# Top-k innermost layout for the router's one-hot pair tables, and relaxed start-up ordering of the first expert pass

A Trainium2 kernel in raw Bass, reviewed for correctness before it was run.

## The reference

~~~python
import numpy as np
import jax
import jax.numpy as jnp
def _softmax(x, axis=-1):
    return jax.nn.softmax(x, axis=axis)
def _gelu(x):
    return jax.nn.gelu(x, approximate=True)
def _silu(x):
    return jax.nn.silu(x)
def _sigmoid(x):
    return jax.nn.sigmoid(x)
def _layernorm(x, axis=-1, eps=1e-05):
    m = jnp.mean(x, axis=axis, keepdims=True)
    v = jnp.var(x, axis=axis, keepdims=True)
    return (x - m) / jnp.sqrt(v + eps)
def _scatter_add(tgt, idx, src, axis=0):
    return tgt.at[idx].add(src)
def _segment_sum(src, seg, n):
    return jax.ops.segment_sum(src, seg, n)
kernel_name = 'mk_macaron_d1_jaxref_r4_c3013c'
def setup_inputs(seed: int=0):
    np.random.seed(seed)
    _w = jnp.asarray
    def _L0_attn_setup():
        import jax, jax.numpy as jnp
        import numpy as np
        B, L, D, N, K = (4, 1024, 256, 64, 3)
        EPS = 1e-06
        def _ssm(x, win, wout, logA, Bp, Cp, logdt):
            dt = jnp.exp(logdt)
            A = -jnp.exp(logA)
            Abar = jnp.exp(A * dt)
            denom = jnp.where(jnp.abs(A) < EPS, jnp.ones_like(A), A)
            frac = jnp.where(jnp.abs(A) < EPS, dt, (Abar - 1.0) / denom)
            Bbar = frac * Bp
            u = jnp.einsum('bld,nd->bln', x, win)
            h0 = jnp.zeros((x.shape[0], win.shape[0]), x.dtype)
            def step(h, ut):
                h = h * Abar + ut * Bbar
                return (h, h * Cp)
            _, ys = jax.lax.scan(step, h0, jnp.swapaxes(u, 0, 1))
            y = jnp.swapaxes(ys, 0, 1)
            return jnp.einsum('bln,dn->bld', y, wout)
        key = jax.random.key(seed)
        ks = jax.random.split(key, 24)
        f32 = jnp.float32
        inp = {'T': jax.random.normal(ks[0], (B, L, D), f32), 'norm_scale': jnp.ones((D,), f32), 'in_w': jax.random.normal(ks[1], (2 * D, D), f32) * (1.0 / np.sqrt(D)), 'in_b': jnp.zeros((2 * D,), f32), 'dw_w': jax.random.normal(ks[2], (D, 1, K), f32) * (1.0 / np.sqrt(K)), 'dw_b': jnp.zeros((D,), f32), 'pw_w': jax.random.normal(ks[3], (D, D), f32) * (1.0 / np.sqrt(D)), 'pw_b': jnp.zeros((D,), f32), 'f_win': jax.random.normal(ks[4], (N, D), f32) * (1.0 / np.sqrt(D)), 'f_wout': jax.random.normal(ks[5], (D, N), f32) * (1.0 / np.sqrt(N)), 'f_logA': jax.random.normal(ks[6], (N,), f32) * 0.02, 'f_B': jax.random.normal(ks[7], (N,), f32) * 0.02, 'f_C': jax.random.normal(ks[8], (N,), f32) * 0.02, 'f_logdt': jnp.array(0.0, f32), 'b_win': jax.random.normal(ks[9], (N, D), f32) * (1.0 / np.sqrt(D)), 'b_wout': jax.random.normal(ks[10], (D, N), f32) * (1.0 / np.sqrt(N)), 'b_logA': jax.random.normal(ks[11], (N,), f32) * 0.02, 'b_B': jax.random.normal(ks[12], (N,), f32) * 0.02, 'b_C': jax.random.normal(ks[13], (N,), f32) * 0.02, 'b_logdt': jnp.array(0.0, f32), 'out_w': jax.random.normal(ks[14], (D, D), f32) * (1.0 / np.sqrt(D)), 'out_b': jnp.zeros((D,), f32)}
        return inp
    _L0_attn_in = _L0_attn_setup()
    def _L0_ffn_setup():
        import jax, jax.numpy as jnp
        import numpy as np
        B, S, H, I, E, K = (2, 512, 256, 512, 8, 2)
        key = jax.random.key(seed)
        k1, k2, k3, k4, k5 = jax.random.split(key, 5)
        scale_h = 1.0 / np.sqrt(H)
        scale_i = 1.0 / np.sqrt(I)
        return {'x': jax.random.normal(k1, (B, S, H), dtype=jnp.float32), 'Wg': jax.random.normal(k2, (H, E), dtype=jnp.float32) * scale_h, 'W11': jax.random.normal(k3, (E, H, I), dtype=jnp.float32) * scale_h, 'W12': jax.random.normal(k4, (E, H, I), dtype=jnp.float32) * scale_h, 'W2': jax.random.normal(k5, (E, I, H), dtype=jnp.float32) * scale_i}
    _L0_ffn_in = _L0_ffn_setup()
    _d = {'L0_attn_T': _L0_attn_in['T'], 'L0_attn_norm_scale': _L0_attn_in['norm_scale'], 'L0_attn_in_w': _L0_attn_in['in_w'], 'L0_attn_in_b': _L0_attn_in['in_b'], 'L0_attn_dw_w': _L0_attn_in['dw_w'], 'L0_attn_dw_b': _L0_attn_in['dw_b'], 'L0_attn_pw_w': _L0_attn_in['pw_w'], 'L0_attn_pw_b': _L0_attn_in['pw_b'], 'L0_attn_f_win': _L0_attn_in['f_win'], 'L0_attn_f_wout': _L0_attn_in['f_wout'], 'L0_attn_f_logA': _L0_attn_in['f_logA'], 'L0_attn_f_B': _L0_attn_in['f_B'], 'L0_attn_f_C': _L0_attn_in['f_C'], 'L0_attn_f_logdt': _L0_attn_in['f_logdt'], 'L0_attn_b_win': _L0_attn_in['b_win'], 'L0_attn_b_wout': _L0_attn_in['b_wout'], 'L0_attn_b_logA': _L0_attn_in['b_logA'], 'L0_attn_b_B': _L0_attn_in['b_B'], 'L0_attn_b_C': _L0_attn_in['b_C'], 'L0_attn_b_logdt': _L0_attn_in['b_logdt'], 'L0_attn_out_w': _L0_attn_in['out_w'], 'L0_attn_out_b': _L0_attn_in['out_b'], 'L0_ffn_Wg': _L0_ffn_in['Wg'], 'L0_ffn_W11': _L0_ffn_in['W11'], 'L0_ffn_W12': _L0_ffn_in['W12'], 'L0_ffn_W2': _L0_ffn_in['W2']}
    _x0 = _d['L0_attn_T']
    _d['L0_attn_T'] = jax.random.normal(jax.random.fold_in(jax.random.key(seed), 1), (1, 4096, 256), dtype=_x0.dtype)
    del _x0
    return _d
def reference(L0_attn_T, L0_attn_norm_scale, L0_attn_in_w, L0_attn_in_b, L0_attn_dw_w, L0_attn_dw_b, L0_attn_pw_w, L0_attn_pw_b, L0_attn_f_win, L0_attn_f_wout, L0_attn_f_logA, L0_attn_f_B, L0_attn_f_C, L0_attn_f_logdt, L0_attn_b_win, L0_attn_b_wout, L0_attn_b_logA, L0_attn_b_B, L0_attn_b_C, L0_attn_b_logdt, L0_attn_out_w, L0_attn_out_b, L0_ffn_Wg, L0_ffn_W11, L0_ffn_W12, L0_ffn_W2):
    def _L0_attn_ref(T, norm_scale, in_w, in_b, dw_w, dw_b, pw_w, pw_b, f_win, f_wout, f_logA, f_B, f_C, f_logdt, b_win, b_wout, b_logA, b_B, b_C, b_logdt, out_w, out_b):
        import jax, jax.numpy as jnp
        import numpy as np
        B, L, D, N, K = (4, 1024, 256, 64, 3)
        EPS = 1e-06
        def _ssm(x, win, wout, logA, Bp, Cp, logdt):
            dt = jnp.exp(logdt)
            A = -jnp.exp(logA)
            Abar = jnp.exp(A * dt)
            denom = jnp.where(jnp.abs(A) < EPS, jnp.ones_like(A), A)
            frac = jnp.where(jnp.abs(A) < EPS, dt, (Abar - 1.0) / denom)
            Bbar = frac * Bp
            u = jnp.einsum('bld,nd->bln', x, win)
            h0 = jnp.zeros((x.shape[0], win.shape[0]), x.dtype)
            def step(h, ut):
                h = h * Abar + ut * Bbar
                return (h, h * Cp)
            _, ys = jax.lax.scan(step, h0, jnp.swapaxes(u, 0, 1))
            y = jnp.swapaxes(ys, 0, 1)
            return jnp.einsum('bln,dn->bld', y, wout)
        rms = jnp.sqrt(jnp.mean(T * T, axis=-1, keepdims=True) + EPS)
        Tn = T / rms * norm_scale
        xz = Tn @ in_w.T + in_b
        x, z = jnp.split(xz, 2, axis=-1)
        gate = jax.nn.sigmoid(z)
        xc = jnp.swapaxes(x, 1, 2)
        xc = jax.lax.conv_general_dilated(xc, dw_w, window_strides=(1,), padding=[(K // 2, K // 2)], dimension_numbers=('NCH', 'OIH', 'NCH'), feature_group_count=D)
        xc = xc + dw_b[None, :, None]
        xc = jnp.einsum('bdl,ed->bel', xc, pw_w) + pw_b[None, :, None]
        x_conv = jnp.swapaxes(xc, 1, 2)
        y_f = _ssm(x_conv, f_win, f_wout, f_logA, f_B, f_C, f_logdt)
        y_b = _ssm(jnp.flip(x_conv, axis=1), b_win, b_wout, b_logA, b_B, b_C, b_logdt)
        y_b = jnp.flip(y_b, axis=1)
        y = (y_f + y_b) * gate
        y = y @ out_w.T + out_b
        return T + y
    def _L0_ffn_ref(x, Wg, W11, W12, W2):
        import jax, jax.numpy as jnp
        import numpy as np
        B, S, H, I, E, K = (2, 512, 256, 512, 8, 2)
        gate_scores = jax.nn.softmax(x @ Wg, axis=-1)
        topk_scores, topk_idx = jax.lax.top_k(gate_scores, K)
        topk_scores = topk_scores / (topk_scores.sum(-1, keepdims=True) + 1e-08)
        gate = jnp.einsum('bsh,ehi->bsei', x, W11)
        value = jnp.einsum('bsh,ehi->bsei', x, W12)
        fused = gate * jax.nn.sigmoid(gate) * value
        expert_out = jnp.einsum('bsei,eih->bseh', fused, W2)
        gathered = jnp.take_along_axis(expert_out, topk_idx[..., None], axis=2)
        out = jnp.sum(topk_scores[..., None] * gathered, axis=2)
        return out
    x = L0_attn_T
    x = x + 0.5 * _L0_ffn_ref(_layernorm(x, axis=-1), L0_ffn_Wg, L0_ffn_W11, L0_ffn_W12, L0_ffn_W2)
    x = x + _L0_attn_ref(_layernorm(x, axis=-1), L0_attn_norm_scale, L0_attn_in_w, L0_attn_in_b, L0_attn_dw_w, L0_attn_dw_b, L0_attn_pw_w, L0_attn_pw_b, L0_attn_f_win, L0_attn_f_wout, L0_attn_f_logA, L0_attn_f_B, L0_attn_f_C, L0_attn_f_logdt, L0_attn_b_win, L0_attn_b_wout, L0_attn_b_logA, L0_attn_b_B, L0_attn_b_C, L0_attn_b_logdt, L0_attn_out_w, L0_attn_out_b)
    x = x + 0.5 * _L0_ffn_ref(_layernorm(x, axis=-1), L0_ffn_Wg, L0_ffn_W11, L0_ffn_W12, L0_ffn_W2)
    return x
_drawn_inputs = setup_inputs
def setup_inputs(seed=0):
    import zlib
    import numpy as np
    out = dict(_drawn_inputs(seed))
    spreads = {'L0_attn_norm_scale': (1.0, 0.2),
     'L0_attn_in_b': (0.0, 0.1),
     'L0_attn_dw_b': (0.0, 0.1),
     'L0_attn_pw_b': (0.0, 0.1),
     'L0_attn_out_b': (0.0, 0.1)}
    factors = {}
    for name, (base, spread) in spreads.items():
        noise = np.random.default_rng([zlib.crc32(name.encode()), seed]).standard_normal(out[name].shape)
        drawn = base * np.exp(spread * noise) if base else spread * noise
        out[name] = jnp.asarray(drawn.astype(out[name].dtype))
    for name, factor in factors.items():
        out[name] = (out[name] * factor).astype(out[name].dtype)
    return out
~~~

## The kernel before

This version passed the check below.

Parts that the change does not touch are left out, as marked.

~~~python
from contextlib import ExitStack
import concourse.bass as bass
from concourse import mybir
F32 = mybir.dt.float32
F32R = mybir.dt.float32r
I32 = mybir.dt.int32
U32 = mybir.dt.uint32
BF16 = mybir.dt.bfloat16
ALU = mybir.AluOpType
ACT = mybir.ActivationFunctionType
AX = mybir.AxisListType
P = 128
L, D = 4096, 256
E, I, TOPK = 8, 512, 2
N = 64
DC, IC = D // P, I // P
NT = L // P
G = 4
CH = G * P
NCH = NT // G
ET = L * TOPK // P + E - 1
NQ = NT * TOPK
QB = 16
NQB = NQ // QB
ROWS = L + P
XG = 4
LN_EPS, RMS_EPS, SUM_EPS, A_EPS = 1e-5, 1e-6, 1e-8, 1e-6
C_NS, C_INB, C_DWW, C_DWB, C_PWB, C_LOGA, C_B, C_C, C_LOGDT = 0, 2, 6, 12, 14, 16, 17, 18, 19
NCOLS = 20
def build(nc, x, wg, w11, w12, w2, in_x, in_gate, pw, wint, woutt, out_wt, out_b, cols, out):
    ctx = ExitStack()
    with ctx:
        def sb(name, shape, dt=F32):
            return ctx.enter_context(nc.sbuf_tensor(name, shape, dt))
        def sem(name):
            return ctx.enter_context(nc.semaphore(name))
        xn_dram = nc.dram_tensor("xn_rows", [ROWS, D], F32, kind="Internal").ap()
        x1_dram = nc.dram_tensor("x1_rows", [ROWS, D], F32, kind="Internal").ap()
        gates_dram = nc.dram_tensor("gate_rows", [P * NT, E], F32, kind="Internal").ap()
        w11_lo_dram = nc.dram_tensor("w11_lo_rows", [P, E * DC * I], F32, kind="Internal").ap()
        w12_lo_dram = nc.dram_tensor("w12_lo_rows", [P, E * DC * I], F32, kind="Internal").ap()
        w2_lo_dram = nc.dram_tensor("w2_lo_rows", [P, E * IC * D], F32, kind="Internal").ap()
        w11_hi = sb("w11_hi", [P, E * DC, I], F32R)
        w12_hi = sb("w12_hi", [P, E * DC, I], F32R)
        with nc.sbuf_tensor("x_all", [P, NT, D], F32) as x_all:
# ... lines 46 to 66 left out
        ABAR, BBAR, UB, EXPA, DT, AA, ADT, DEN, RDEN, FRAC, ONE, UALL = range(12)
        with nc.sbuf_tensor("seq", [P, DC, L + 8], F32) as seq, nc.sbuf_tensor("gate", [P, DC, L], F32) as gate:
# ... lines 69 to 74 left out
        with nc.sbuf_tensor("states", [P, 2, CH], F32) as states:
# ... lines 76 to 78 left out
        with nc.sbuf_tensor("work", [P, 7168], F32) as work:
# ... lines 80 to 102 left out
        fence, table = sb("fence", [P, 1]), sb("table", [P, 1])
        def part(at, *shape):
            n = 1
            for s in shape:
                n *= s
            v = work[:, at:at + n]
            if len(shape) == 2:
                v = v.rearrange("p (a b) -> p a b", b=shape[1])
            if len(shape) == 3:
                v = v.rearrange("p (a b c) -> p a b c", b=shape[1], c=shape[2])
            return v
        xin = [part(b * 1024, G, D) for b in range(2)]
# ... lines 115 to 117 left out
        W = CH + 2
        xt1_hi = [lo2_place[:, b * DC * W:(b + 1) * DC * W].rearrange("p (c l) -> p c l", l=W) for b in range(2)]
        half1 = lo_place[:, L + 8:2 * (L + 8)]
        xt1_lo = [half1[:, at:at + DC * W].rearrange("p (c l) -> p c l", l=W) for at in (2048, 2048 + DC * W)]
        m_hi, m_lo = (half1[:, at:at + 3 * DC * P].rearrange("p (k c n) -> p k c n", k=3, c=DC) for at in (0, 3 * DC * P))
        gate_hi = ft_hi[1].rearrange("p c k -> p (c k)").rearrange("p (c n) -> p c n", c=DC)
        gate_lo = half1[:, 6 * DC * P:6 * DC * P + DC * D].rearrange("p (c n) -> p c n", c=DC)
        tap_w = seq[:, 1, 2048:2048 + 3 * DC * P].rearrange("p (k c n) -> p k c n", k=3, c=DC)
        t_rows, x2 = ([seq[:, 1, at + b * 1024:at + (b + 1) * 1024].rearrange("p (t d) -> p t d", d=D) for b in range(2)] for at in (0, 2048))
        def part16(at, *shape):
            n = 1
            for k in shape:
                n *= k
            v = work[:, at:at + n // 2].bitcast(BF16)
            if len(shape) == 2:
                v = v.rearrange("p (a b) -> p a b", b=shape[1])
            if len(shape) == 3:
                v = v.rearrange("p (a b c) -> p a b c", b=shape[1], c=shape[2])
            return v
        place_row = part16(0, P, QB)
        vals = part(1024, NT, E)
        top_e = part(1280, NT, E).bitcast(U32)
        onehot = part16(1536, TOPK, E, NT)
        chosen = part16(1792, E * NT)
        upto = part16(1920, E * NT)
        slot, shifted = part(1920, NQ), part(1920 + NQ, NQ)
        tile_q, place_q = part16(2048, NQ), part16(2080, NQ)
        small = part(2112, 48)
        sums = part(2304, 4 * NT)
        at_e = part(2160, E * NT)
        picked = part(2416, TOPK, NT, E)
        pair_tile = [part16(at, 2, ET, QB) for at in (5344, 2160)]
        pair_place = [part16(at, P, QB) for at in (3296, 4320)]
        tile_row = part16(6480, ET, QB)
        behind, ones = part16(6144, P), part16(6208, P)
        seg = part16(6272, E, NT)
        past_end, past_ends = part(1024, ET, E - 1), part(1024 + ET * (E - 1), ET)
        pw_sb = part(6144, DC, D)
        wint_sb = part(6656, DC, P)
        woutt_sb = part(6912, D)
        zeros = states[:, 0, 0:D]
        w2_piece = [a[:, h, :] for a in (in_sb, states) for h in range(2)]
        iota_i = xg[2][:, 0:P].bitcast(I32)
        bank = [ctx.enter_context(nc.psum_tensor(f"bank{k}", [P, 512], F32)) for k in range(8)]
        ps_t = bank[0:2]
        ps_p = bank[2:6]
        ps_l = bank[6]
        ps_u = bank[7]
        ps_x, ps_f = bank[0], bank[1]
        ps_t1, ps_u1 = [bank[0:2], [bank[3], bank[6]]], [bank[7], bank[2]]
        ps_g, ps_v = bank[2:4], bank[4:6]
        s_cols, s_setw, s_wg, s_attw = (sem(n) for n in ("s_cols", "s_setw", "s_wg", "s_attw"))
        s_w2 = [sem(f"s_w2_{b}") for b in range(4)]
        w2_hi_ready, w2_lo_pool, w2_lo_dve, w2_lo_in = sem("w2_hi_ready"), sem("w2_lo_pool"), sem("w2_lo_dve"), sem("w2_lo_in")
        w2_lo_out = [sem(f"w2_lo_out{b}") for b in range(4)]
        tap_ready, m_done, m_step, m_ready, lo_step, xlo_ready = (sem(n) for n in ("tap_ready", "m_done", "m_step", "m_ready", "lo_step", "xlo_ready"))
        pool_const, const_ready = sem("pool_const"), sem("const_ready")
# ... lines 175 to 178 left out
        hi11_ready, hi12_ready, lo11_ready, lo12_ready, lo_out, lo_in, xt_step = (sem(n) for n in ("hi11_ready", "hi12_ready", "lo11_ready", "lo12_ready", "lo_out", "lo_in", "xt_step"))
        x1_out = sem("x1_out")
        x_in = [sem(f"x_in{b}") for b in range(2)]
        x_out = [sem(f"x_out{b}") for b in range(2)]
# ... lines 183 to 200 left out
        RS = 33
        GATHERS = [(ET - p + XG - 1) // XG for p in range(XG)]
        W2_PIECES = E * IC // 2
        W2_POOL = W2_PIECES - 4
        @block.sync
        def _(sp):
# ... lines 207 to 233 left out
            for k in range(W2_PIECES):
                if k < W2_POOL:
                    sp.wait_ge(w2_lo_pool, k + 1)
                else:
                    sp.wait_ge(w2_lo_dve, k - W2_POOL + 1)
                sp.dma_start(w2_lo_dram[:, k * 2 * D:(k + 1) * 2 * D], w2_piece[k % 4]).then_inc(w2_lo_out[k % 4], 16)
                if k == 3:
                    load_w2(3)
            sp.dma_start(x1_dram[0:L, :].rearrange("(p t) d -> p (t d)", p=P), x.rearrange("(p t) d -> p (t d)", p=P)).then_inc(x1_out, 16)
            for b in range(4):
                sp.wait_ge(w2_lo_out[b], 16 * (W2_PIECES // 4))
            sp.dma_start(inx_sb, in_x.rearrange("(c p) n -> p c n", p=P)).then_inc(s_attw, 16)
            sp.dma_start(ing_sb, in_gate.rearrange("(c p) n -> p c n", p=P)).then_inc(s_attw, 16)
            sp.dma_start(outw_sb[:], out_wt.rearrange("(c p) n -> p c n", p=P)).then_inc(s_attw, 16)
            sp.dma_start(outb_sb[:], out_b.to_broadcast([P, D])).then_inc(s_attw, 16)
            def load_w2_lo(r, e, b):
                n = e * 16 + E * 16 * r
# ... lines 251 to 318 left out
        def _(pool):
            step = 0
            def link(ins):
                nonlocal step
                step += 1
                ins.then_inc(pool_const, 1)
                pool.wait_ge(pool_const, step)
            nc.gpsimd.memset(zeros, 0.0)
            nc.gpsimd.memset(neg_half[:], -0.5)
# ... lines 328 to 330 left out
            nc.gpsimd.affine_select(out=ident[:], in_=ident[:], compare_op=ALU.not_equal, fill=1.0, base=0,
                                    pattern=[[-1, P]], channel_multiplier=1)
            nc.gpsimd.iota(e_row[:], pattern=[[1, E]], base=0, channel_multiplier=0, allow_small_or_imprecise_dtypes=True)
            nc.gpsimd.iota(pad_id[:], pattern=[[1, 1]], base=L + 1, channel_multiplier=1, allow_small_or_imprecise_dtypes=True)
            nc.gpsimd.iota(p_plus_1[:], pattern=[[1, 1]], base=1, channel_multiplier=1, allow_small_or_imprecise_dtypes=True)
            nc.gpsimd.iota(tile_of_q[:], pattern=[[1, NT], [0, TOPK]], base=0, channel_multiplier=0,
                           allow_small_or_imprecise_dtypes=True).then_inc(const_ready, 1)
            def rsqrt_ln(k, b):
                pool.wait_ge(mv_ready, k + 1)
                nc.gpsimd.tensor_tensor(vars_[:, b, 0, :], mv[:, b, :, 1], ln_eps[:], ALU.add).then_inc(rstd_step, 1)
                pool.wait_ge(rstd_step, k + 1)
                nc.gpsimd.tensor_tensor(rstd[:, b, 0, :], vars_[:, b, 0, :], neg_half[:], ALU.pow).then_inc(rstd_ready, 1)
            def rsqrt_rms(i, b):
                k = i + NCH
                pool.wait_ge(mv_ready, k + 1)
                nc.gpsimd.tensor_copy(x1_mean[:, bass.ds(i * G, G)], mv[:, b, :, 0])
                nc.gpsimd.tensor_tensor(vars_[:, b, 0, :], mv[:, b, :, 1], ln_eps[:], ALU.add).then_inc(kept, 1)
                nc.gpsimd.tensor_scalar(vars_[:, b, 1, :], mv[:, b, :, 1], 1.0 + RMS_EPS, LN_EPS * RMS_EPS, ALU.mult, ALU.add).then_inc(rstd_step, 1)
                pool.wait_ge(rstd_step, k + 1)
                nc.gpsimd.tensor_tensor(rstd[:, b, 1, :], vars_[:, b, 1, :], neg_half[:], ALU.pow).then_inc(rstd_ready, 1)
                pool.wait_ge(kept, i * 2 + 1)
                nc.gpsimd.tensor_tensor(x1_rstd[:, bass.ds(i * G, G)], vars_[:, b, 0, :], neg_half[:], ALU.pow).then_inc(kept, 1)
            def residual(i, m, b):
                pool.wait_ge(t_ready, i + 1)
                if not isinstance(m, int):
                    pool.wait_ge(x_out[b], m * 16)
                    pool.wait_ge(norm_ready, i + (2 * NCH - 1))
                nc.gpsimd.tensor_tensor(x2[b], xin[b], t_rows[b], ALU.add).then_inc(res_step, 1)
                pool.wait_ge(res_step, i + 1)
                nc.gpsimd.tensor_tensor(x2[b], x2[b], outb_sb[:].unsqueeze(1).to_broadcast([P, G, D]), ALU.add).then_inc(res_ready, 1)
            def route_consts(r):
                if r == 0:
                    pool.wait_ge(wct_ready, 1)
                else:
                    pool.wait_ge(o_done, NCH)
                nc.gpsimd.memset(ones, 1.0)
                nc.gpsimd.memset(behind, -1.0)
                link(nc.gpsimd.memset(seg, 1.0))
                nc.gpsimd.memset(seg[:, :, 0], 0.0)
                nc.gpsimd.affine_select(out=behind, in_=behind, compare_op=ALU.is_ge, fill=0.0, base=0,
                                        pattern=[[-1, P]], channel_multiplier=1).then_inc(route_const, 1)
                nc.gpsimd.iota(place_row, pattern=[[-1, P], [0, QB]], base=0, channel_multiplier=0, allow_small_or_imprecise_dtypes=True)
                nc.gpsimd.iota(tile_row, pattern=[[1, ET], [0, QB]], base=0, channel_multiplier=0,
                               allow_small_or_imprecise_dtypes=True).then_inc(route_const, 1)
            def experts(r):
                base = r * ET
                def gather(t):
                    if t >= XG:
                        pool.wait_ge(xg_tr, t + (base + 1 - XG))
                    nc.gpsimd.indirect_dma_start(xg[t % XG], None, xn_dram,
                                                 bass.IndirectOffsetOnAxis(ap=idx_i[:, t:t + 1], axis=0)).then_inc(xg_in[t % XG], 16)
                def gather_gates(t):
                    nc.gpsimd.indirect_dma_start(gates_in[:, t % XG * E:(t % XG + 1) * E], None, gates_dram,
                                                 bass.IndirectOffsetOnAxis(ap=idx_g[:, t:t + 1], axis=0)).then_inc(gates_here[t % XG], 16)
                def scatter(t):
                    pool.wait_ge(ye_ready, t + (base + 1))
                    if t + base > 0:
                        pool.wait_ge(added, 16 * (t + base))
                    nc.gpsimd.indirect_dma_start(x1_dram if r == 0 else out, bass.IndirectOffsetOnAxis(ap=idx_i[:, t:t + 1], axis=0), yb[t % 2], None,
                                                 compute_op=ALU.add).then_inc(added, 16)
                pool.wait_ge(slots_ready, r + 1)
                for b in range(2):
                    pool.wait_ge(xn_out[b], 16 * (NCH // 2) * (r + 1))
                pool.wait_ge(pads_out, 48)
                if r == 0:
                    pool.wait_ge(x1_out, 16)
                else:
                    for b in range(2):
                        pool.wait_ge(x_out[b], 16 * (NCH // 2))
                for t in range(XG):
                    gather(t)
                pool.wait_ge(gates_out, 16 * (r + 1))
                for t in range(XG):
                    gather_gates(t)
                for t in range(ET):
                    if t + XG < ET:
                        gather(t + XG)
                    if t >= 3:
                        scatter(t - 3)
                        if t + 1 >= XG and t + 1 < ET:
                            gather_gates(t + 1)
                for t in range(ET - 3, ET):
                    scatter(t)
            def low_part(e):
                k = slice(e * DC, (e + 1) * DC)
                pool.wait_ge(hi12_ready, e + 1)
                nc.gpsimd.tensor_tensor(w12_lo[:, k, :], w12_raw[:, k, :], w12_hi[:, k, :].bitcast(F32), ALU.subtract).then_inc(lo12_ready, 1)
            def low_w2(k):
                pool.wait_ge(w2_hi_ready, k + 1)
                nc.gpsimd.tensor_tensor(w2_piece[k % 4], w2_piece[k % 4], w2_hi[:, 2 * k:2 * k + 2, :].bitcast(F32).rearrange("p c d -> p (c d)"),
                                        ALU.subtract).then_inc(w2_lo_pool, 1)
            for k in range(NCH):
                rsqrt_ln(k, k % 2)
                if k >= 4:
                    low_part(k - 4)
            route_consts(0)
            for e in range(NCH - 4, NCH - 2):
# ... lines 428 to 434 left out
            experts(0)
            with pool.Fori(0, NCH // 2) as j:
                for b in range(2):
                    rsqrt_rms(j * 2 + b, b)
            pool.wait_ge(s_attw, 64)
            for b in range(2):
                residual(b, 0, b)
            with pool.Fori(0, NCH // 2 - 1) as j:
                for b in range(2):
                    rsqrt_ln(j * 2 + (b + 2 * NCH), b)
# ... lines 445 to 450 left out
        def _(act):
# ... lines 452 to 462 left out
            def logits_out(n, c):
                act.wait_ge(logits_done, n + 1)
                nc.scalar.activation(logits[:, bass.ds(c * G, G), :].rearrange("p t e -> p (t e)"), ps_l[:, 0:G * E], ACT.Copy).then_inc(logits_copied, 1)
            def load_table(function):
                nc.scalar.activation(table[:], ssm[:, ONE:ONE + 1], function)
            def split_w2(pieces):
                for k in pieces:
                    b, m = k % 4, k // 4
                    act.wait_ge(s_w2[m], 16)
                    if m == 0:
                        act.wait_ge(pads_out, 48)
                    else:
                        act.wait_ge(w2_lo_out[b], m * 16)
                    split_w2_piece(k, b)
            def split_w2_piece(k, b):
# ... lines 478 to 632 left out
        def _(dve):
            def chain(sem_, start):
                at = [start]
                def link(ins, wait=True):
                    at[0] += 1
                    ins.then_inc(sem_, 1)
                    if wait:
                        dve.wait_ge(sem_, at[0])
                return link, at
            v = lambda k: ssm[:, k:k + 1]
            def ssm_vectors():
                link, at = chain(ssm_step, 0)
                dve.wait_ge(const_ready, 1)
                dve.wait_ge(ssm_exp, 2)
# ... lines 647 to 656 left out
            def rows_of(b):
                return lambda t: xin[b][:, t, :]
            def ln_stats(k, b, src):
                for t in range(G):
# ... lines 661 to 672 left out
            def router(r):
                dve.wait_ge(logits_copied, NCH * (r + 1))
                for b in range(2):
                    dve.wait_ge(xn_out[b], 16 * (NCH // 2) * (r + 1))
                    if r == 1:
                        dve.wait_ge(x_out[b], 16 * (NCH // 2))
                link, at = chain(route_step, r * RS)
                lg = logits[:]
                by_k = lambda a: a.rearrange("p t k -> p k t")
                flat = lambda a: a.rearrange("p t e -> p (t e)")
                for t in range(NT):
                    last = nc.vector.max(vals[:, t, :], lg[:, t, :])
# ... lines 685 to 687 left out
                link(last)
                link(nc.vector.tensor_tensor(onehot, by_k(top_e.bitcast(I32)[:, :, 0:TOPK]).unsqueeze(2).to_broadcast([P, TOPK, E, NT]),
                                             e_row[:].unsqueeze(1).unsqueeze(3).to_broadcast([P, TOPK, E, NT]), ALU.is_equal))
                of_k = [onehot[:, k].rearrange("p e t -> p (e t)") for k in range(TOPK)]
                link(nc.vector.tensor_tensor(chosen, of_k[0], of_k[1], ALU.add))
                dve.wait_ge(route_const, 2 * r + 1)
                nc.vector.tensor_tensor_scan(upto, seg.rearrange("p e t -> p (e t)"), chosen, 0.0, ALU.mult, ALU.add).then_inc(counts_ready, 1)
                nc.vector.tensor_tensor(lg, lg, vals[:, :, 0:1].to_broadcast([P, NT, E]), ALU.subtract).then_inc(below_max, 1)
                shift, shifted_sum, tiles, first, ends = (small[:, at_:at_ + E] for at_ in (0, 8, 17, 25, 33))
                one = ssm[:, ONE:ONE + 1].to_broadcast([P, E])
                up_to_tile = float(3 * 2 ** 29)
                link(nc.vector.memset(small[:, 16:17], 0.0))
                dve.wait_ge(ranks_done, r + 1)
                rank_ps, cnt = ps_u[:, 0:NT * E], ps_u[:, NT * E:NT * E + E]
                link(nc.vector.tensor_scalar(shift, cnt, P / 2 - 0.5, up_to_tile, ALU.add, ALU.add))
                link(nc.vector.tensor_scalar(tiles, shift, -up_to_tile, float(P), ALU.add, ALU.max))
                link(nc.vector.tensor_tensor_scan(first, one, small[:, 16:16 + E], 0.0, ALU.mult, ALU.add))
                link(nc.vector.tensor_tensor(at_e.rearrange("p (e t) -> p e t", e=E), rank_ps.rearrange("p (e t) -> p e t", e=E),
                                             first.unsqueeze(2).to_broadcast([P, E, NT]), ALU.add))
                link(nc.vector.tensor_tensor(picked, onehot.rearrange("p k e t -> p k t e"),
                                             at_e.rearrange("p (e t) -> p t e", e=E).unsqueeze(1).to_broadcast([P, TOPK, NT, E]), ALU.mult))
                link(nc.vector.reduce_sum(by_k(slot.rearrange("p (t k) -> p t k", k=TOPK)), picked, AX.X))
                link(nc.vector.tensor_scalar(shifted, slot, 0.5 - P / 2, up_to_tile, ALU.add, ALU.add))
                nc.vector.tensor_scalar(tile_q, shifted, -up_to_tile, 1.0 / P, ALU.add, ALU.mult)
                link(nc.vector.scalar_tensor_tensor(place_q, shifted, -up_to_tile, slot, ALU.add, ALU.subtract))
                dve.wait_ge(route_const, 2 * r + 2)
                for g in range(NQB):
                    b = g % 2
                    q = slice(g * QB, (g + 1) * QB)
                    across = lambda a, n: a[:, q].unsqueeze(1).to_broadcast([P, n, QB])
                    if g >= 2:
                        dve.wait_ge(inv_used, r * (NQB - 1) + g - 1)
                    here, of_tile = pair_tile[b][:, 0], pair_tile[b][:, 1]
                    link(nc.vector.tensor_tensor(here, tile_row, across(tile_q, ET), ALU.is_equal))
                    nc.vector.tensor_tensor(pair_place[b], place_row, across(place_q, P), ALU.is_equal)
                    link(nc.vector.tensor_tensor(of_tile, here, across(tile_of_q[:], ET), ALU.mult))
                    nc.vector.tensor_scalar(here, here, p_plus_1[:], None, ALU.mult).then_inc(oh_ready, 1)
                link(nc.vector.tensor_tensor_scan(ends, one, tiles, 0.0, ALU.mult, ALU.add))
                link(nc.vector.tensor_scalar(ends, ends, 1.0 / P, None, ALU.mult))
                link(nc.vector.tensor_tensor(past_end, tile_row[:, :, 0:1].to_broadcast([P, ET, E - 1]),
                                             ends[:, 0:E - 1].unsqueeze(1).to_broadcast([P, ET, E - 1]), ALU.is_ge))
                dve.wait_ge(inv_done, r + 1)
                inv_p, inv_t = ps_l[:, 0:ET], ps_l[:, ET:2 * ET]
                pad, token = at_e[:, 0:ET], at_e[:, ET:2 * ET]
                nc.vector.tensor_scalar(pad, inv_p, 0.0, pad_id[:], ALU.is_equal, ALU.mult)
                link(nc.vector.tensor_copy(token, inv_t))
                link(nc.vector.scalar_tensor_tensor(token, token, float(P), inv_p, ALU.mult, ALU.add))
                nc.vector.scalar_tensor_tensor(idx_i[:], token, -1.0, pad, ALU.add, ALU.add).then_inc(slots_ready, 1)
                link(nc.vector.reduce_sum(past_ends, past_end, AX.X))
                nc.vector.tensor_copy(tile_ends[:], ends)
                nc.vector.tensor_copy(eid[:, 0:2], past_ends[:, 0:2])
                nc.vector.scalar_tensor_tensor(eid[:, 2:ET], past_ends[:, 0:ET - 2], float(E), past_ends[:, 2:ET], ALU.mult, ALU.add)
                nc.vector.tensor_scalar(eid[:, ET:ET + 2], past_ends[:, ET - 2:ET], float(E), None, ALU.mult).then_inc(tiles_ready, 1)
# ... lines 741 to 749 left out
                link(nc.vector.reciprocal(share, divisor))
                nc.vector.scalar_tensor_tensor(lg, lg, 0.5, share.unsqueeze(2).to_broadcast([P, NT, E]), ALU.mult, ALU.mult).then_inc(gates_ready, 1)
                if r == 0:
                    for k in range(W2_POOL, W2_PIECES):
                        dve.wait_ge(w2_hi_ready, k + 1)
                        nc.vector.tensor_tensor(w2_piece[k % 4], w2_piece[k % 4], w2_hi[:, 2 * k:2 * k + 2, :].bitcast(F32).rearrange("p c d -> p (c d)"),
                                                ALU.subtract).then_inc(w2_lo_dve, 1)
                dve.wait_ge(slots_ready, r + 1)
                assert at[0] == (r + 1) * RS, at[0] - r * RS
            def experts(r):
                base = r * ET
                def rows_in(t, p):
                    dve.wait_ge(xg_tr, t + (base + 1))
                    hi, lo = (a[p].rearrange("p c k -> p (c k)") for a in (xt_hi, xt_lo))
                    nc.vector.tensor_copy(hi, ps_x[:, 0:D]).then_inc(xt_step, 1)
                    dve.wait_ge(xt_step, t + (base + 1))
                    nc.vector.tensor_tensor(lo, ps_x[:, 0:D], hi.bitcast(F32), ALU.subtract).then_inc(xt_ready, 1)
                def hidden_low(t, p):
                    dve.wait_ge(ft_hi_ready, t + (base + 1))
                    hi, lo = (a[p].rearrange("p c k -> p (c k)") for a in (ft_hi, ft_lo))
                    nc.vector.tensor_tensor(lo, ps_f[:], hi.bitcast(F32), ALU.subtract).then_inc(ft_ready, 1)
                def tile(t, p, first=False, last=False):
                    dve.wait_ge(sg_ready, t + (base + 1))
                    nc.vector.tensor_tensor(sg[p], sg[p], ps_g[p][:], ALU.mult).then_inc(f_step, 1)
                    if not last:
                        rows_in(t + 1, 1 - p)
                    if not first:
                        hidden_low(t - 1, 1 - p)
                    dve.wait_ge(f_step, t + (base + 1))
                    dve.wait_ge(v_done, t + (base + 1))
                    nc.vector.tensor_tensor(fu[p], sg[p], ps_v[p][:], ALU.mult).then_inc(f_ready, 1)
                rows_in(0, 0)
                tile(0, 0, first=True)
                with dve.Fori(0, ET // 2 - 1) as h:
                    tile(h * 2 + 1, 1)
                    tile(h * 2 + 2, 0)
                tile(ET - 2, 1)
                tile(ET - 1, 0, last=True)
                hidden_low(ET - 1, 0)
            def stats_x(k, j, b):
                dve.wait_ge(x_in[b], j * 16 + 16)
                ln_stats(k, b, x_of(k))
            def x_of(k):
                return lambda t: x_all[:, bass.ds(k * G + t, 1), :].rearrange("p a d -> p (a d)")
            def norm_x(k, j, b):
                dve.wait_ge(tr_done, k - 1)
                dve.wait_ge(xn_out[b], j * 16)
                ln_apply(k, b, x_of(k))
            def low_part(e):
                k = bass.ds(e * DC, DC)
# ... lines 800 to 832 left out
            def rows_low(i, b, last=False):
# ... lines 834 to 837 left out
                dve.wait_ge(lo_step, i + 1)
                zero = seq[:, 0, 0:DC].unsqueeze(2)
                for a in (xt1_hi, xt1_lo):
                    if isinstance(i, int) and i == 0:
                        ins = nc.vector.tensor_copy(a[b][:, :, 0:1], zero)
                    else:
                        nc.vector.tensor_copy(a[b][:, :, 0:1], a[1 - b][:, :, CH:CH + 1].bitcast(F32))
                        ins = nc.vector.tensor_copy(a[1 - b][:, :, CH + 1:CH + 2], a[b][:, :, 1:2].bitcast(F32))
# ... lines 846 to 851 left out
            def scan_forward(c):
                here = seq[0:N, 0, bass.ds(c * CH + 1, CH)]
                dve.wait_ge(u_ready, c + 1)
                dve.wait_ge(fwd_done, c + 1)
                nc.vector.tensor_tensor_scan(here, ssm[0:N, ABAR:ABAR + 1].to_broadcast([N, CH]), here,
                                             seq[0:N, 0, bass.ds(c * CH, 1)], ALU.mult, ALU.add).then_inc(fwd_done, 1)
            dve.wait_ge(lo_out, 32 * E)
# ... lines 859 to 930 left out
            def x2_of(b):
                return lambda t: x2[b][:, t, :]
            def norm_x2(i, m, b):
                dve.wait_ge(tr_done, i + (2 * NCH - 1))
# ... lines 935 to 958 left out
            experts(1)
        @block.tensor
        def _(pe):
            def transposes(k, b):
# ... lines 963 to 965 left out
                for t in range(G):
                    for h in range(DC):
                        last = nc.tensor.transpose(ps_t[h][:, t * P:(t + 1) * P], xn[b][:, t, h * P:(h + 1) * P], ident[:])
                last.then_inc(tr_done, 1)
            def route_chunk(k, n, b):
# ... lines 971 to 973 left out
                for t in range(G):
                    for h in range(DC):
                        last = nc.tensor.matmul(ps_l[:, t * E:(t + 1) * E], xnt[b][:, h, t * P:(t + 1) * P], wg_sb[:, h, :],
                                                start=(h == 0), stop=(h == DC - 1))
                last.then_inc(logits_done, 1)
            def fold():
                pe.wait_ge(s_setw, 48)
                pe.wait_ge(s_cols, 16)
                for dc in range(DC):
                    for ec in range(DC):
                        nc.tensor.matmul(ps_p[0][:, dc * P:(dc + 1) * P], pw_sb[:, ec, dc * P:(dc + 1) * P], wint_sb[:, ec, :],
                                         start=(ec == 0), stop=(ec == DC - 1))
                for ec in range(DC):
                    last = nc.tensor.matmul(ps_p[1][:, 0:1], wint_sb[:, ec, :], col[:, C_PWB + ec:C_PWB + ec + 1], start=(ec == 0), stop=(ec == DC - 1))
                last.then_inc(wct_done, 1)
            def router(r):
                pe.wait_ge(route_const, 2 * r + 1)
                pe.wait_ge(counts_ready, r + 1)
                nc.tensor.matmul(ps_u[:, 0:NT * E], behind, chosen, start=True, stop=False)
                mm = nc.tensor.matmul(ps_u[:, 0:NT * E], ones, upto, start=False, stop=True)
                if r == 0:
                    mm.then_inc(ye_done, 1)
                per_tile = upto.rearrange("p (e t) -> p t e", t=NT)
                nc.tensor.matmul(ps_u[:, NT * E:NT * E + E], ones, per_tile[:, NT - 1, :], start=True, stop=True).then_inc(ranks_done, 1)
                for g in range(NQB):
                    b = g % 2
                    pe.wait_ge(oh_ready, r * NQB + g + 1)
                    for q in range(QB):
                        last = nc.tensor.matmul(ps_l[:, 0:2 * ET], pair_place[b][:, :, q], pair_tile[b][:, :, :, q],
                                                start=(g == 0 and q == 0), stop=(g == NQB - 1 and q == QB - 1))
                    last.then_inc(inv_done if g == NQB - 1 else inv_used, 1)
            def experts(r):
                base = r * ET
                def rows_in(h, p):
                    pe.wait_ge(xg_in[p], (h + (r * GATHERS[p] + 1)) * 16)
                    for c in range(DC):
                        last = nc.tensor.transpose(ps_x[:, c * P:(c + 1) * P], xg[p][:, c * P:(c + 1) * P], ident[:])
                    last.then_inc(xg_tr, 1)
                def up(p, w_hi_sb, w_lo_sb, dst, e, done):
                    for c in range(DC):
                        of = lambda w: w[:, bass.ds(e * DC + c, 1), :].rearrange("p a i -> p (a i)")
                        parts = ((xt_hi, w_hi_sb), (xt_hi, w_lo_sb), (xt_lo, w_hi_sb))
                        for n, (xt, w) in enumerate(parts):
                            last = nc.tensor.matmul(dst[p][:], xt[p][:, c, :], of(w), start=(c == 0 and n == 0),
                                                    stop=(c == DC - 1 and n == len(parts) - 1))
                    last.then_inc(done, 1)
                def hidden_in(t, p):
# ... lines 1021 to 1023 left out
                    for c in range(IC):
                        last = nc.tensor.transpose(ps_f[:, c * P:(c + 1) * P], fu[p][:, c * P:(c + 1) * P], ident[:])
                    last.then_inc(f_tr, 1)
                def down(t, p, e):
                    if r == 0 and isinstance(t, int) and t == 0:
                        pe.wait_ge(w2_hi_ready, W2_PIECES)
                    pe.wait_ge(w2_lo_in, e * 16 + (16 + E * 16 * r))
                    if isinstance(t, int) and t == ET - 1:
# ... lines 1032 to 1034 left out
                    for c in range(IC):
# ... lines 1036 to 1038 left out
                        for n, (f, w) in enumerate(parts):
                            last = nc.tensor.matmul(ps_u[:, 0:D], f[p][:, c, :], w, start=(c == 0 and n == 0),
                                                    stop=(c == IC - 1 and n == len(parts) - 1))
                    last.then_inc(ye_done, 1)
                def experts_of(t):
                    both = pe.value_load(eid[0:1, bass.ds(t, 1)], min_val=0, max_val=E * E - 1)
                    return both & (E - 1), (both >> (E - 1).bit_length()).with_bounds(min_val=0, max_val=E - 1)
                def tile(t, h, q):
                    p = q % 2
                    e, e_before = experts_of(t)
                    early = t if isinstance(t, int) else ET
                    pe.wait_ge(xt_ready, t + (base + 1))
                    up(p, w11_hi, w11_lo, ps_g, e, g_done)
# ... lines 1052 to 1060 left out
                if r == 0:
                    pe.wait_ge(lo11_ready, E)
                    pe.wait_ge(lo12_ready, E)
                else:
                    pe.wait_ge(lo_in, 32)
                rows_in(0, 0)
# ... lines 1067 to 1112 left out
            def ssm_in(c, b, last=False):
                pe.wait_ge(xlo_ready, c + (1 if last else 2))
                if not (isinstance(c, int) and c < 2):
                    pe.wait_ge(u_ready, c - 1)
# ... lines 1117 to 1195 left out
def kernel(**inputs):
# ... lines 1197 to 1215 left out
    ins = [nc.dram_tensor(k, v.shape, mybir.dt.from_np(v.dtype), kind="ExternalInput").ap() for k, v in arrays.items()]
    out = nc.dram_tensor("out_rows", [ROWS, D], F32, kind="ExternalOutput").ap()
# ... lines 1218 to 1221 left out
~~~

## The change

The router's one-hot tables are laid out as token group, row, choice, so the two choices of a token are adjacent bf16 elements. The comparisons then have a unit-step innermost run, and the constant rows `place_row` and `tile_row` shrink to `TOPK` copies. In the first expert pass the row gathers no longer wait for the copy of `x` into `x1_dram`; only the first accumulating scatter does. The Vector engine takes over the wait that protects the staging area of the low `w2` parts, and each loop trip issues its scatter before the next gather.

~~~diff
--- before.py
+++ after.py
@@ -132,10 +132,12 @@
             if len(shape) == 2:
                 v = v.rearrange("p (a b) -> p a b", b=shape[1])
             if len(shape) == 3:
                 v = v.rearrange("p (a b c) -> p a b c", b=shape[1], c=shape[2])
+            if len(shape) == 4:
+                v = v.rearrange("p (a b c d) -> p a b c d", b=shape[1], c=shape[2], d=shape[3])
             return v
-        place_row = part16(0, P, QB)
+        place_row = part16(0, P, TOPK)
         vals = part(1024, NT, E)
         top_e = part(1280, NT, E).bitcast(U32)
         onehot = part16(1536, TOPK, E, NT)
         chosen = part16(1792, E * NT)
@@ -145,11 +147,11 @@
         small = part(2112, 48)
         sums = part(2304, 4 * NT)
         at_e = part(2160, E * NT)
         picked = part(2416, TOPK, NT, E)
-        pair_tile = [part16(at, 2, ET, QB) for at in (5344, 2160)]
-        pair_place = [part16(at, P, QB) for at in (3296, 4320)]
-        tile_row = part16(6480, ET, QB)
+        pair_tile = [part16(at, 2, QB // TOPK, ET, TOPK) for at in (5344, 2160)]
+        pair_place = [part16(at, QB // TOPK, P, TOPK) for at in (3296, 4320)]
+        tile_row = part16(6480, ET, TOPK)
         behind, ones = part16(6144, P), part16(6208, P)
         seg = part16(6272, E, NT)
         past_end, past_ends = part(1024, ET, E - 1), part(1024 + ET * (E - 1), ET)
         pw_sb = part(6144, DC, D)
@@ -368,10 +370,10 @@
                 link(nc.gpsimd.memset(seg, 1.0))
                 nc.gpsimd.memset(seg[:, :, 0], 0.0)
                 nc.gpsimd.affine_select(out=behind, in_=behind, compare_op=ALU.is_ge, fill=0.0, base=0,
                                         pattern=[[-1, P]], channel_multiplier=1).then_inc(route_const, 1)
-                nc.gpsimd.iota(place_row, pattern=[[-1, P], [0, QB]], base=0, channel_multiplier=0, allow_small_or_imprecise_dtypes=True)
-                nc.gpsimd.iota(tile_row, pattern=[[1, ET], [0, QB]], base=0, channel_multiplier=0,
+                nc.gpsimd.iota(place_row, pattern=[[-1, P], [0, TOPK]], base=0, channel_multiplier=0, allow_small_or_imprecise_dtypes=True)
+                nc.gpsimd.iota(tile_row, pattern=[[1, ET], [0, TOPK]], base=0, channel_multiplier=0,
                                allow_small_or_imprecise_dtypes=True).then_inc(route_const, 1)
             def experts(r):
                 base = r * ET
                 def gather(t):
@@ -383,31 +385,32 @@
                     nc.gpsimd.indirect_dma_start(gates_in[:, t % XG * E:(t % XG + 1) * E], None, gates_dram,
                                                  bass.IndirectOffsetOnAxis(ap=idx_g[:, t:t + 1], axis=0)).then_inc(gates_here[t % XG], 16)
                 def scatter(t):
                     pool.wait_ge(ye_ready, t + (base + 1))
+                    if t + base == 0:
+                        pool.wait_ge(x1_out, 16)
                     if t + base > 0:
                         pool.wait_ge(added, 16 * (t + base))
                     nc.gpsimd.indirect_dma_start(x1_dram if r == 0 else out, bass.IndirectOffsetOnAxis(ap=idx_i[:, t:t + 1], axis=0), yb[t % 2], None,
                                                  compute_op=ALU.add).then_inc(added, 16)
                 pool.wait_ge(slots_ready, r + 1)
                 for b in range(2):
                     pool.wait_ge(xn_out[b], 16 * (NCH // 2) * (r + 1))
                 pool.wait_ge(pads_out, 48)
-                if r == 0:
-                    pool.wait_ge(x1_out, 16)
-                else:
+                if r == 1:
                     for b in range(2):
                         pool.wait_ge(x_out[b], 16 * (NCH // 2))
                 for t in range(XG):
                     gather(t)
                 pool.wait_ge(gates_out, 16 * (r + 1))
                 for t in range(XG):
                     gather_gates(t)
                 for t in range(ET):
+                    if t >= 3:
+                        scatter(t - 3)
                     if t + XG < ET:
                         gather(t + XG)
                     if t >= 3:
-                        scatter(t - 3)
                         if t + 1 >= XG and t + 1 < ET:
                             gather_gates(t + 1)
                 for t in range(ET - 3, ET):
                     scatter(t)
@@ -713,14 +716,15 @@
                 dve.wait_ge(route_const, 2 * r + 2)
                 for g in range(NQB):
                     b = g % 2
                     q = slice(g * QB, (g + 1) * QB)
-                    across = lambda a, n: a[:, q].unsqueeze(1).to_broadcast([P, n, QB])
+                    across = lambda a, n: a[:, q].rearrange("p (t k) -> p t k", k=TOPK).unsqueeze(2).to_broadcast([P, QB // TOPK, n, TOPK])
+                    rows_ = lambda a, n: a.unsqueeze(1).to_broadcast([P, QB // TOPK, n, TOPK])
                     if g >= 2:
                         dve.wait_ge(inv_used, r * (NQB - 1) + g - 1)
                     here, of_tile = pair_tile[b][:, 0], pair_tile[b][:, 1]
-                    link(nc.vector.tensor_tensor(here, tile_row, across(tile_q, ET), ALU.is_equal))
-                    nc.vector.tensor_tensor(pair_place[b], place_row, across(place_q, P), ALU.is_equal)
+                    link(nc.vector.tensor_tensor(here, rows_(tile_row, ET), across(tile_q, ET), ALU.is_equal))
+                    nc.vector.tensor_tensor(pair_place[b], rows_(place_row, P), across(place_q, P), ALU.is_equal)
                     link(nc.vector.tensor_tensor(of_tile, here, across(tile_of_q[:], ET), ALU.mult))
                     nc.vector.tensor_scalar(here, here, p_plus_1[:], None, ALU.mult).then_inc(oh_ready, 1)
                 link(nc.vector.tensor_tensor_scan(ends, one, tiles, 0.0, ALU.mult, ALU.add))
                 link(nc.vector.tensor_scalar(ends, ends, 1.0 / P, None, ALU.mult))
@@ -777,8 +781,11 @@
                         hidden_low(t - 1, 1 - p)
                     dve.wait_ge(f_step, t + (base + 1))
                     dve.wait_ge(v_done, t + (base + 1))
                     nc.vector.tensor_tensor(fu[p], sg[p], ps_v[p][:], ALU.mult).then_inc(f_ready, 1)
+                if r == 0:
+                    for b in (2, 3):
+                        dve.wait_ge(w2_lo_out[b], 16 * (W2_PIECES // 4))
                 rows_in(0, 0)
                 tile(0, 0, first=True)
                 with dve.Fori(0, ET // 2 - 1) as h:
                     tile(h * 2 + 1, 1)
@@ -998,9 +1005,9 @@
                 for g in range(NQB):
                     b = g % 2
                     pe.wait_ge(oh_ready, r * NQB + g + 1)
                     for q in range(QB):
-                        last = nc.tensor.matmul(ps_l[:, 0:2 * ET], pair_place[b][:, :, q], pair_tile[b][:, :, :, q],
+                        last = nc.tensor.matmul(ps_l[:, 0:2 * ET], pair_place[b][:, q // TOPK, :, q % TOPK], pair_tile[b][:, :, q // TOPK, :, q % TOPK],
                                                 start=(g == 0 and q == 0), stop=(g == NQB - 1 and q == QB - 1))
                     last.then_inc(inv_done if g == NQB - 1 else inv_used, 1)
             def experts(r):
                 base = r * ET
~~~

## The check

The check is the build for the chip, then a run in the instruction-level simulator with its race detector on. The run must end, and the outputs must be finite and agree with the reference within bounds. The ways it can end:

A. it passes
B. a data race: two accesses to the same memory (SBUF, PSUM or DRAM) that nothing orders, a PSUM bank conflict among them
C. a semaphore race: a wait that different increments can meet, or an increment or clear that is not ordered with a wait and can change what the wait sees
D. deadlock or hang: instructions wait on each other for ever, whether the build finds the cycle, the simulator stops, or the run times out
E. NaN or inf turns up in an output or on the way
F. wrong values: finite, but they differ from the reference by more than the check allows
G. a read of memory that was never written or still holds another tile's data, or an access out of bounds
H. the build refuses the kernel: no space, an operand or instruction that the hardware rules do not allow, or a check of the builder such as low-precision accumulation
I. the chip stops the program with an error

## The review, before the run

**Layout.** `across` gives `[p, t, n, k] = a[p, g*16 + 2t + k]`, and the tensor engine reads `[:, q // TOPK, :, q % TOPK]`, so q = 2t + k on both sides. `slot` is filled as `"p (t k)"` and `tile_of_q` by `[[1, NT], [0, TOPK]]`, the same order. The moving operand `pair_tile[b][:, :, q // TOPK, :, q % TOPK]` is [P, 2, 71], so columns 0:71 are still `inv_p` and 71:142 still `inv_t`.

**Sizes.** `pair_tile` has 2·8·71·2 = 2272 bf16 elements, or 1136 words: 2160–3296 and 5344–6480. `pair_place` has 2048 elements, or 1024 words: 3296–4320 and 4320–5344. None has grown. `place_row` now ends at word 128 and `tile_row` at 6551. The remaining visible reader, `tile_row[:, :, 0:1]`, is valid with two copies. The new rank-4 branch of `part16` is what `pair_tile` needs.

**Operand rules.** The comparisons use the partition plus three free dims, as the existing `onehot` instruction does. The bf16 odd-`q` offsets are aligned to two bytes, which the Trainium skill's SBUF page allows. The stationary step is 2 elements.

**Router counts.** The number of `link` calls is unchanged, so `RS = 33` and its assertion hold. `oh_ready`, `inv_used` and `inv_done` keep their counts, and the wait from g = 2 still guards the double buffers. Values up to 127 are exact in bf16.

**`x1_dram`.** The copy increments `x1_out` to 16. Scatter 0 of pass 0 now waits for it through `if t + base == 0`, and every later scatter waits for `added` from its predecessor. The gathers read `xn_dram`, guarded by `xn_out` and `pads_out`. Pass 1 keeps its `x_out` waits.

**The staging area.** This is the place that deserves the least trust. The old early wait also held the whole pass behind SP's stores from `w2_piece`, which lives in `in_sb` and `states`. Those allocations are partly hidden. `xt_hi` and `xt_lo` come to 1024 words, exactly the size of `states`, which fits the choice of pieces 2 and 3 in the new wait.

There are 16 pieces, four per semaphore, so `16 * (W2_PIECES // 4)` = 64 is the full count and no subset can meet it. The wait precedes `rows_in(0, 0)`. The hidden writes by ACT and the `up` matmuls follow `xt_ready`, so they inherit it.

Pieces 0 and 1 lie in `in_sb`. SP waits for all four semaphores before it issues the `in_x` loads. Those loads already ran alongside the expert pass in the passing version, so expert buffers cannot share that memory.

The first gathers and the first transposes into `ps_x` start earlier. In pass 1 the gathers already begin right after `slots_ready`, so `xg` cannot overlap router scratch still in use. Bank 0 was evacuated before the logits matmuls on the same engine. `gates_in` still waits for `gates_out`.

**Deadlock.** The Vector engine raises `w2_lo_dve` four times in the router, before its new wait. SP can therefore issue pieces 12 to 15 without anything from the expert pass.

**Scatter before gather.** At trip t, `scatter(t - 3)` needs tile t−3 finished, and gathers up to t+3 are already issued. The `eid` encoding pairs a tile with the one two before it, so `down(t - 3)` belongs to tile t−1. The two `xt` buffers and single `ps_x` keep the PE's row transposes near t or t+1. Gates for t−3 were issued on trip t−4 or in the prologue. `gather_gates(t + 1)` still follows `scatter(t - 3)`, whose `ye_ready` wait frees its slot. `gather(t + XG)` keeps its `xg_tr` wait. Gather counts per slot are unchanged.

**Numerics and initialisation.** The products and sums are the same as before, and every element read by the matmuls is written by the comparisons or by the multiplications after them.

Chances: A 0.89, B 0.05, C 0.01, D 0.01, E 0.005, F 0.01, G 0.01, H 0.01, I 0.005.

Forecast: A

## The result

The version passed the check. It also gave the right result on a Trainium2 chip.

## An earlier try

An earlier version of this change failed with a data race:

~~~text
RaceCondition: Single-core race (core 0)
WRITE(xt_hi0) without proper synchronization with prior op WRITE(states) which is DVE instruction #241, but this WRITE is only synchronized with DVE instructions through #237.
Prior Instruction I-4198 : DVE TensorTensor wait:S[w2_hi_ready]>=15 out=[dt.float32@states_set:[[1024, 128], [1, 512]]] in=[dt.float32@states_set:[[1024, 128], [1, 512]], dt.float32@w2_hi_set+7168:[[8192, 128], [1, 512]]] op=AluOpType.subtract  update:S[w2_lo_dve]++1
Current Instruction I-4203 : DVE TensorCopy wait:S[xg_tr]>=1 out=[dt.float32r@xt_hi0_set:[[256, 128], [1, 256]]] in=[dt.float32@bank0_set:[[512, 128], [1, 256]]]  update:S[xt_step]++1
~~~

From that version to this one:

~~~diff
--- before.py
+++ after.py
@@ -776,18 +776,21 @@
                     dve.wait_ge(sg_ready, t + (base + 1))
                     nc.vector.tensor_tensor(sg[p], sg[p], ps_g[p][:], ALU.mult).then_inc(f_step, 1)
                     if not last:
                         rows_in(t + 1, 1 - p)
                     if not first:
                         hidden_low(t - 1, 1 - p)
                     dve.wait_ge(f_step, t + (base + 1))
                     dve.wait_ge(v_done, t + (base + 1))
                     nc.vector.tensor_tensor(fu[p], sg[p], ps_v[p][:], ALU.mult).then_inc(f_ready, 1)
+                if r == 0:
+                    for b in (2, 3):
+                        dve.wait_ge(w2_lo_out[b], 16 * (W2_PIECES // 4))
                 rows_in(0, 0)
                 tile(0, 0, first=True)
                 with dve.Fori(0, ET // 2 - 1) as h:
                     tile(h * 2 + 1, 1)
                     tile(h * 2 + 2, 0)
                 tile(ET - 2, 1)
                 tile(ET - 1, 0, last=True)
                 hidden_low(ET - 1, 0)
             def stats_x(k, j, b):
~~~

## Which parts matter

Each of these was run through the same check:

- the change without its part at lines 136 to 137 (from `return v`) of the kernel before: was refused by the build ("AssertionError: tensor_tensor free size mismatch: AP[0] has 1 elements per partition, AP[1] has 1136 elements per partition /   line 1223, in kernel: build(nc, *ins, out) /   line 633, in build: @block.vector")
- the change without its part at lines 387 to 397 (from `if t + base > 0:`) of the kernel before: passed the check
- the change without its part at lines 781 to 1002 (from `rows_in(0, 0)`) of the kernel before: was refused by the build ("AssertionError: matmul output partition dimension mismatch: expected 16 (lhsT free dimension), but got 128 /   line 1222, in kernel: build(nc, *ins, out) /   line 964, in build: @block.tensor")

## Why

**The staging area is the place that decided it.** `w2_piece` is `in_sb` halves 0 and 1, then `states` halves 0 and 1. The earlier try shows that `xt_hi0` overlaps `states`. Its prior write waited `w2_hi_ready` >= 15, so it is the subtract for k = 14, and 14 % 4 = 2 is `states` half 0. The later write is the `TensorCopy` of `rows_in(0, 0)`.

Both are Vector instructions, and program order on one engine did not satisfy the detector: the copy was "only synchronized with DVE instructions through #237", while the subtract is #241.

In the kernel before, the ordering was a by-product. The subtract raises `w2_lo_dve`, and SP waits for that before storing the piece. SP issues the `x1_dram` copy only after the piece loop. Pool waited `x1_out` before the first gather, and the gather feeds the PE transpose that raises `xg_tr`. Taking `pool.wait_ge(x1_out, 16)` out of the start of the pass cut that path.

The final version replaces it with `dve.wait_ge(w2_lo_out[b], 16 * (W2_PIECES // 4))` for b in (2, 3). `W2_PIECES` is 8·4/2 = 16, so each semaphore gets four stores and ends at 64. The value 64 on b = 2 needs the store of piece 14, which SP issues after `w2_lo_dve` >= 3. The value 64 on b = 3 needs piece 15, after `w2_lo_dve` >= 4. The wait therefore orders the subtracts and also the stores' reads of `states`.

Slips near it, not run: a count of 48 on b = 2 would be met by pieces 2, 6 and 10, with piece 14 still open. Waiting on b = 2 alone would leave the store of piece 15 unordered.

**The wait does not deadlock.** In code order the Vector engine runs its four subtracts inside `router(0)`, before the wait in `experts(0)`. SP's stores need those subtracts and Pool's, which come before Pool's own `experts(0)`, as SP's count `w2_lo_pool` and the passing run show.

**`x1_dram`.** The first accumulating scatter now waits `x1_out` under `if t + base == 0`, and each later scatter waits `added` from the one before. Dropping that wait would leave the accumulate with no wait on `x1_out` (not run). With the part at lines 387 to 397 left out, the early wait stays and the version also passes. Moving the wait is therefore not needed for correctness, and the new Vector wait does no harm beside the old one.

**Scatter before gather.** That same run kept the swapped order, as did the final version, so the swap does not hang. At t = 3, `scatter(0)` waits with gathers 0 to 6 already issued. Tile 0 does not need gather 7.

**Layout.** The comparisons write `[t, row, k]`, and the matmul reads `q // TOPK` and `q % TOPK`, so q = 2t + k. The matmuls sum over all q, so what must hold is that both operands of one matmul take the same `[t, k]` and that the loop takes each pair once. With the part that holds the PE indices left out, the old `pair_place[b][:, :, q]` selects 8·2 = 16 elements where 128 output partitions are wanted, and the build refuses it. Without the rank-4 branch of `part16`, `pair_tile[b][:, 0]` is one element against 8·71·2 = 1136, and the build refuses that too.

A slip that kept the shapes, such as giving the two operands of one matmul different `[t, k]`, would not be stopped by these shape checks (not run).

**Not settled.** The part at lines 781 to 1002 holds both the Vector wait and the PE indices, and its build stopped before any race check; only the earlier try isolates the wait. In the kernel before, no wait in the printed lines orders the completion of the last stores out of `states` before the write of `xt_hi0`; the stores and the `x1_dram` copy go out on SP's queue in that order, and whether the detector counts that is not shown.

## On a chip

The version also gave the right result on a Trainium2 chip, as reported above, so no numerical doubt is left for the inputs of that run. One right run does not show that ordering holds under every timing; that rests on the waits in the code and the race detector. No run shows whether the new layout is faster, since no timing is shown. The comparisons in the kernel before already had unit-step innermost runs, of `QB` elements; what the new layout changes for the matmul operands is their step, from 16 elements to 2.

## The review in hindsight

The forecast was right. The deciding step was naming the staging area as least trustworthy, sizing `xt_hi` and `xt_lo` against `states`, and closing the overlap with the full count of 64. The earlier try failed at exactly that overlap.

One sentence goes further than SP's own waits show: "The old early wait also held the whole pass behind SP's stores from `w2_piece`". SP issues the `x1_dram` copy before its own waits on `w2_lo_out`. In the printed lines the waits of SP's that `x1_out` carries are therefore those on `w2_lo_pool` and `w2_lo_dve`; SP itself had not yet waited for the completion of the last stores, which went out on its queue before the copy.

The review also treated the hazard as one against SP's stores only. The pair the detector named was the Vector engine's own subtract against its own later copy. The new wait covers both, so the conclusion stands.

## What to carry to other kernels

When a wait is moved later or removed, list everything it ordered by accident, not only the buffer it names; here a wait for a DRAM copy also ordered two writes to aliased SBUF. Two Vector instructions that write aliased memory still needed a semaphore path or an explicit drain between them in this check. When waiting for the last DMAs out of a staging buffer, use the full final count on each semaphore whose pieces share the memory. When a layout changes, compare the indices on the writer's and reader's sides, and between operands that are read together, because a mismatch that keeps the shapes passes shape checks like the two seen here.
